# A change to a kernel

A Trainium2 kernel in Tile for eight cores. Each change is traced through the code before it is run; then its result is given, and at the end why.

## The inputs

From the reference program:

~~~python
kernel_name = 'mk_xattn_ffn_d1_seqx_r4_040e11'
~~~

The reference program's inputs, by name, type and shape, before any split over the cores:

~~~text
x: bfloat16 [128, 128, 256]
ctx_1024: bfloat16 [128, 128, 256]
L0_xattn_Wq: bfloat16 [256, 256]
L0_xattn_bq: bfloat16 [256]
L0_xattn_Wk: bfloat16 [256, 256]
L0_xattn_bk: bfloat16 [256]
L0_xattn_Wv: bfloat16 [256, 256]
L0_xattn_bv: bfloat16 [256]
L0_xattn_Wo: bfloat16 [256, 256]
L0_xattn_bo: bfloat16 [256]
L0_ffn_router_w: bfloat16 [32, 256]
L0_ffn_router_b: bfloat16 [32]
L0_ffn_weights1: bfloat16 [32, 256, 64]
L0_ffn_bias1: bfloat16 [32, 64]
L0_ffn_weights2: bfloat16 [32, 64, 256]
L0_ffn_bias2: bfloat16 [32, 256]
~~~

## The kernel

This version passes the check below. Parts that the changes do not touch are left out, as marked.

~~~python
import contextlib
import numpy as np
import ml_dtypes
import concourse.bass as bass
import concourse.tile as tile
from concourse import mybir
from concourse.libnrt import PhysicalAddress
from concourse.replica_groups import get_dma_mask_from_physical, logical_to_physical_core_id
BF = mybir.dt.bfloat16
F32 = mybir.dt.float32
I32 = mybir.dt.int32
AF = mybir.ActivationFunctionType
ALU = mybir.AluOpType
AX = mybir.AxisListType
P = 128
T = 16
D = 256
E = 32
G = 4
PHASES = ((0, 12, 128), (12, 16, 64))
XROWS = 8192
ALLC = ("core_a", "core_b", "hbm")
def input_shard_spec():
    return {"x": (ALLC, None, None), "ctx_1024": (ALLC, None, None)}
def _np_bf(a):
    return np.ascontiguousarray(np.asarray(a, dtype=np.float32).astype(ml_dtypes.bfloat16))
def kernel(tc, ins, outs):
    nc = tc.nc
    out = outs[0]
    x, ctx = ins["x"], ins["ctx_1024"]
    ident_d = nc.inline_tensor(_np_bf(np.eye(P)), name="c_ident")
    tri_d = nc.inline_tensor(_np_bf(np.triu(np.ones((P, P)), 1)), name="c_tri")
    par = (np.arange(P) // 16) % 2
    mask_d = nc.inline_tensor(np.stack([par == 0, par == 1], 1).astype(np.float32), name="c_mask")
    sel = np.zeros((P, P), np.float32)
    sel[0] = 1
    sel[64] = 1
    sel_d = nc.inline_tensor(_np_bf(sel), name="c_sel")
    sel64 = np.zeros((P, P), np.float32)
    sel64[0, :64] = 1
    sel64[64, 64:] = 1
    sel64_d = nc.inline_tensor(_np_bf(sel64), name="c_sel64")
    eb = np.stack([np.arange(E) * 128, np.arange(E) * 64])
    ebase_d = nc.inline_tensor(np.tile(eb[None], (P, 1, 1)).astype(np.float32), name="c_ebase")
    with (
        tc.sbuf_pool(name="const", bufs=1) as ap,
        tc.sbuf_pool(name="wk", bufs=2) as wk,
        contextlib.ExitStack() as px_,
    ):
        psS = px_.enter_context(tc.psum_pool(name="psS", bufs=2))
        psA = px_.enter_context(tc.psum_pool(name="psA", bufs=1))
        psM = px_.enter_context(tc.psum_pool(name="psM", bufs=3))
        xs = [nc.dram_tensor("xs_scratch%d" % k, (XROWS, D), BF) for k in range(2)]
        ys = [nc.dram_tensor("ys_scratch%d" % k, (XROWS, D), BF) for k in range(2)]
        ident = ap.tile([P, P], BF, name="ident")
        tri = ap.tile([P, P], BF, name="tri")
        ones = ap.tile([P, P], BF, name="ones")
        selt = ap.tile([P, P], BF, name="selt")
        selt64 = ap.tile([P, P], BF, name="selt64")
        mask = ap.tile([P, 2], F32, name="mask")
        ebase = ap.tile([P, 2, E], F32, name="ebase")
        w1 = ap.tile([P, E, 2, 64], BF, name="w1")
        w2 = ap.tile([P, 16, D], BF, name="w2")
        b2p = ap.tile([P, 16, D], BF, name="b2p")
        b1t = ap.tile([P, 16], F32, name="b1t")
        b1b = ap.tile([P, 16], BF, name="b1b")
        x2 = ap.tile([P, T, D], BF, name="x2")
        destf = ap.tile([P, T], F32, name="destf")
        desti = ap.tile([P, T], I32, name="desti")
        land = [ap.tile([P, 7, G * D], BF, name="land%d" % g) for g in range(4)]
        x_sb = ap.tile([P, T, D], BF, name="x_sb")
        c_sb = ap.tile([P, T, D], BF, name="c_sb")
        zt = ap.tile([P, 4 * D], BF, name="zt")
        nc.sync.dma_start(ident[:], ident_d[:, :])
        wsb = {}
        for n in ("Wq", "Wk", "Wv", "Wo"):
            wsb[n] = ap.tile([P, 2, D], BF, name="w_" + n)
        def ldw(eng, n):
            eng.dma_start(wsb[n][:], ins["L0_xattn_" + n][:, :].rearrange("(k p) d -> p k d", p=P))
        def ldx(g, n=G):
            s = slice(g * G, g * G + n)
            nc.sync.dma_start(x_sb[:, s, :], x[s, :, :].rearrange("b p d -> p b d"))
        def ldc(g, n=G):
            s = slice(g * G, g * G + n)
            nc.scalar.dma_start(c_sb[:, s, :], ctx[s, :, :].rearrange("b p d -> p b d"))
# ... lines 86 to 90 left out
        rw_sb = ap.tile([E, D], BF, name="rw_sb")
        nc.scalar.dma_start(rw_sb[:], ins["L0_ffn_router_w"][:, :])
        cols = {}
        cbt = ap.tile([P, 4, 2], BF, name="cbt")
        cft = ap.tile([P, 4, 2], F32, name="cft")
# ... lines 96 to 100 left out
        bo_bc = ap.tile([P, D], BF, name="bo_bc")
# ... lines 102 to 108 left out
        rb_bc = ap.tile([P, E], BF, name="rb_bc")
        nc.sync.dma_start(rb_bc[:], ins["L0_ffn_router_b"][:].partition_broadcast(P))
        nc.gpsimd.dma_start(tri[:], tri_d[:, :])
        nc.gpsimd.dma_start(ebase[:], ebase_d[:, :, :])
        mh = ap.tile([P, T], F32, name="mh")
        nc.vector.memset(mh[:], -0.5)
        warm = ap.tile([P, 1], F32, name="warm")
# ... lines 116 to 118 left out
        V = ap.tile([P, T, 16, 17], BF, name="V")
        nc.vector.memset(V[:, :, :, 16:17], 1.0)
        R = ap.tile([P, T + 2, E], BF, name="R")
        nc.vector.memset(R[:], 0.0)
        def late_loads():
            for k, n in ((0, 8), (1, 4)):
                nc.sync.dma_start(
                    xs[k][0 : n * 512, :].rearrange("(q p f) d -> p q (f d)", p=P, f=4),
                    zt[:].unsqueeze(1).to_broadcast([P, n, 4 * D]),
                )
            nc.sync.dma_start(w1[:], ins["L0_ffn_weights1"][:, :, :].rearrange("e (p k) h -> p e k h", k=2))
            for q in range(2):
                nc.sync.dma_start(
                    w2[64 * q : 64 * q + 64, :, :],
                    ins["L0_ffn_weights2"][:, :, :].rearrange("(j q) h d -> q h j d", q=2)[q],
                )
                nc.sync.dma_start(
                    b2p[64 * q : 64 * q + 1, :, :],
                    ins["L0_ffn_bias2"][:, :].rearrange("(j q) d -> q j d", q=2)[q : q + 1],
                )
                nc.sync.dma_start(
                    b1b[64 * q : 64 * q + 64, :],
                    ins["L0_ffn_bias1"][:, :].rearrange("(j q) h -> q h j", q=2)[q],
                )
            nc.sync.dma_start(selt[:], sel_d[:, :])
            nc.sync.dma_start(selt64[:], sel64_d[:, :])
        wqT = ap.tile([P, 2, D], BF, name="wqT")
        wkT = ap.tile([P, 2, D], BF, name="wkT")
        wvT = ap.tile([P, 2, D], BF, name="wvT")
        woR = ap.tile([P, 2, D + E], BF, name="woR")
        rwT = ap.tile([P, 2, 2, E], BF, name="rwT")
        bop = ap.tile([P, D + E], BF, name="bop")
        bof = ap.tile([P, D + E], F32, name="bof")
        sel2 = ap.tile([P, P], BF, name="sel2")
# ... lines 153 to 156 left out
        rbf = ap.tile([P, E], F32, name="rbf")
        bqs = ap.tile([P, 2], F32, name="bqs")
        Z = ap.tile([P, T, E], F32, name="Z")
        mv1 = ap.tile([P, T, 2], F32, name="mv1")
        mv2 = ap.tile([P, T, 2], F32, name="mv2")
        rs1 = ap.tile([P, T], F32, name="rs1")
        sd1 = ap.tile([P, T], F32, name="sd1")
        nm1 = ap.tile([P, T], F32, name="nm1")
        rs2 = ap.tile([P, T], F32, name="rs2")
        sd2 = ap.tile([P, T], F32, name="sd2")
        nm2 = ap.tile([P, T], F32, name="nm2")
        M = ap.tile([P, T, E], BF, name="M")
        recs = ap.tile([P, T, 16], F32, name="recs")
        badi = ap.tile([P, 1], I32, name="badi")
        def mm(shape, dt):
            return psM.tile(shape, dt, name="mm")
        gb = [dict() for _ in range(4)]
        def ln1_stats(t):
            st = wk.tile([P, 6], F32, name="st")
            nc.vector.bn_stats(st[:], x_sb[:, t, :])
            nc.vector.bn_aggr(mv1[:, t, :], st[:])
        def ln1_a(g):
            ts = slice(g * G, g * G + G)
            ve = wk.tile([P, G], F32, name="ve1")
            nc.vector.tensor_scalar(ve[:], mv1[:, ts, 1], 1e-5, None, ALU.add)
            nc.vector.tensor_scalar(nm1[:, ts], mv1[:, ts, 0], -1.0, None, ALU.mult)
            nc.gpsimd.tensor_tensor(rs1[:, ts], ve[:], mh[:, 0:G], ALU.pow)
        def ln1_b(g):
            ts = slice(g * G, g * G + G)
            eng = nc.vector if g < 2 else nc.gpsimd
            eng.tensor_tensor(nm1[:, ts], nm1[:, ts], rs1[:, ts], ALU.mult)
            gb[g]["xn"] = wk.tile([P, G, D], BF, name="xn")
            for i in range(G):
                t = g * G + i
                eng.tensor_scalar(gb[g]["xn"][:, i, :], x_sb[:, t, :], rs1[:, t : t + 1], nm1[:, t : t + 1], ALU.mult, ALU.add)
        def ln1_c(g):
            ts = slice(g * G, g * G + G)
            nc.vector.scalar_tensor_tensor(sd1[:, ts], mv1[:, ts, 1], 1e-5, rs1[:, ts], ALU.add, ALU.mult)
        def tr(g, nm):
            src = gb[g]["xn"][:] if nm == "xnT" else c_sb[:, g * G : g * G + G, :]
            pt = mm([P, 2, G, P], BF)
            for dk in range(2):
                for i in range(G):
                    nc.tensor.transpose(pt[:, dk, i, :], src[:, i, dk * P : dk * P + P], ident[:])
            d = wk.tile([P, 2, G * P], BF, name=nm, bufs=3 if nm == "xnT" else 2)
            nc.vector.tensor_copy(d[:], pt[:].rearrange("p k a b -> p k (a b)"))
            gb[g][nm] = d
        def qk_mm(g, p):
            b = gb[g]
            if p == 0:
                b["qT"] = wk.tile([P, 2, 512], BF, name="qT")
                b["kT"] = [wk.tile([P, 2, 512], BF, name="kT%d" % q) for q in range(2)]
            pk = mm([P, 512], F32)
            for dk in range(2):
                nc.tensor.matmul(pk[:], wkT[:, dk, p * P : p * P + P], b["cT"][:, dk, :], start=dk == 0, stop=dk == 1)
            pq = mm([P, 512], F32)
            for dk in range(2):
                nc.tensor.matmul(pq[:], wqT[:, dk, p * P : p * P + P], b["xnT"][:, dk, :], start=dk == 0, stop=dk == 1)
            b["pk"], b["pq"] = pk, pq
        def qk_act(g, p):
            b = gb[g]
            kk = wk.tile([P, 512], BF, name="kk")
            nc.scalar.activation(kk[:], b["pk"][:], AF.Identity, bias=cols["bk"][:, p : p + 1])
            nc.scalar.activation(b["qT"][:, p, :], b["pq"][:], AF.Identity, bias=bqs[:, p : p + 1])
            b["kk"] = kk
        def qk_dve(g, p):
            b = gb[g]
            for q in range(2):
                nc.vector.tensor_scalar(b["kT"][q][:, p, :], b["kk"][:], mask[:, q : q + 1], None, ALU.mult)
        def vz_mm(g, a0):
            b = gb[g]
            pv = mm([P, 2, D], F32)
            for a in range(2):
                i = a0 * 2 + a
                for dk in range(2):
                    nc.tensor.matmul(pv[:, a, :], b["cT"][:, dk, i * P : i * P + P], wvT[:, dk, :], start=dk == 0, stop=dk == 1)
            b["pv%d" % a0] = pv
        def vz_act(g, a0):
            t = g * G + a0 * 2
            nc.scalar.copy(V[:, t : t + 2, :, 0:16], gb[g]["pv%d" % a0][:].rearrange("p a (h e) -> p a h e", e=16))
        PTs = {}
        def scores(t, rr):
# ... lines 239 to 241 left out
            if rr == 0:
                PTs[t] = wk.tile([P, 4, 512], BF, name="PT", bufs=3)
            ps = psS.tile([P, 2, 512], F32, name="S")
# ... lines 245 to 257 left out
        def av_mm(t):
            PT = PTs.pop(t)
            av = avt[t][0]
            for r in range(4):
                for pp in range(2):
                    for q in range(2):
                        h = 8 * pp + 2 * r + q
                        c0 = (pp * 2 + q) * P
                        nc.tensor.matmul(av[:, h, :], PT[:, r, c0 : c0 + P], V[:, t, h, :], start=True, stop=True)
        def av_dve(t):
            av = avt[t][0]
            rec = recs[:, t, :]
            nc.vector.reciprocal(rec, av[:, :, 16])
            att = wk.tile([P, 16, 16], BF, name="att")
            nc.vector.tensor_tensor(att[:], av[:, :, 0:16], rec.unsqueeze(2).to_broadcast([P, 16, 16]), ALU.mult)
            atts[t] = att
        aTs = {}
        def o1_mm(t, pt):
            af = atts.pop(t)[:].rearrange("p a b -> p (a b)")
            for dk in range(2):
                nc.tensor.transpose(pt[:, dk, :], af[:, dk * P : dk * P + P], ident[:])
        def o1_dve(t, pt):
            aT = wk.tile([P, 2, P], BF, name="aT")
            nc.vector.tensor_copy(aT[:], pt)
            aTs[t] = aT
        def a_tile(ta, to):
            bank = psA.tile([P, 512], F32, name="av")
            if ta is not None:
                avt[ta] = (bank[:, 0:272].rearrange("p (h e) -> p h e", e=17),)
            return bank[:, 384:512].bitcast(BF).rearrange("p (k c) -> p k c", c=P)
        pos = {}
        def by_pe(t):
            return True
        def pre(g):
            for i in range(G):
                t = g * G + i
                if not by_pe(t):
                    xp = wk.tile([P, D], F32, name="xp", bufs=4)
                    nc.gpsimd.tensor_tensor(xp[:], x_sb[:, t, :], bof[:, 0:D], ALU.add)
                    gb[g][i] = xp
# ... lines 298 to 317 left out
        def o2_act(t):
            if by_pe(t):
                nc.scalar.copy(x2[:, t, :], pos[t][:, 0:D])
        def o2_dve(t):
            po = pos[t]
            g, i = divmod(t, G)
            if not by_pe(t):
                nc.vector.tensor_tensor(x2[:, t, :], po[:, 0:D], gb[g].pop(i)[:], ALU.add)
            zt_ = wk.tile([P, E], F32, name="zt_")
            nc.vector.tensor_copy(zt_[:], po[:, D : D + E])
            nc.vector.scalar_tensor_tensor(Z[:, t, :], po[:, 288:320], sd1[:, t : t + 1], zt_[:], ALU.mult, ALU.add)
            st2 = wk.tile([P, 6], F32, name="st2")
            nc.vector.bn_stats(st2[:], x2[:, t, :])
            nc.vector.bn_aggr(mv2[:, t, :], st2[:])
        def phase_of(g):
            for k, (a, b_, c) in enumerate(PHASES):
                if a <= g * G < b_:
                    return k
        def r1a(g):
            ts = slice(g * G, g * G + G)
            ve = wk.tile([P, G], F32, name="ve2")
            nc.vector.tensor_scalar(ve[:], mv2[:, ts, 1], 1e-5, None, ALU.add)
            nc.vector.tensor_scalar(nm2[:, ts], mv2[:, ts, 0], -1.0, None, ALU.mult)
            nc.gpsimd.tensor_tensor(rs2[:, ts], ve[:], mh[:, 0:G], ALU.pow)
            nc.gpsimd.tensor_tensor(nm2[:, ts], nm2[:, ts], rs2[:, ts], ALU.mult)
            gb[g]["xn2"] = wk.tile([P, G, D], BF, name="xn2")
            for i in range(G):
                t = g * G + i
                eng = nc.vector if g == 3 and i % 2 else nc.gpsimd
                eng.tensor_scalar(gb[g]["xn2"][:, i, :], x2[:, t, :], rs2[:, t : t + 1], nm2[:, t : t + 1], ALU.mult, ALU.add)
        def r1b(g):
            ts = slice(g * G, g * G + G)
            val = wk.tile([P, G, E], F32, name="val")
            nc.vector.tensor_tensor(val[:], Z[:, ts, :], rs2[:, ts].unsqueeze(2).to_broadcast([P, G, E]), ALU.mult)
            nc.vector.tensor_tensor(val[:], val[:], rbf[:].unsqueeze(1).to_broadcast([P, G, E]), ALU.add)
            mx = wk.tile([P, G], F32, name="mx")
            nc.vector.tensor_reduce(mx[:], val[:], AX.X, ALU.max)
            nc.vector.tensor_tensor(M[:, ts, :], val[:], mx[:].unsqueeze(2).to_broadcast([P, G, E]), ALU.is_ge)
        def r2a(g):
            ts = slice(g * G, g * G + G)
            k = phase_of(g)
            first = g * G == PHASES[k][0]
            prt = pos[g * G + 6] if g < 3 else mm([P, 512], F32)
            prk = prt[:, 320 : 320 + G * E].rearrange("p (a b) -> p a b", b=E)
            nc.tensor.matmul(prk, tri[:], M[:, ts, :], start=True, stop=False)
            for d in range(1, G):
                nc.tensor.matmul(prk[:, d:, :], ones[:], M[:, g * G : g * G + G - d, :], start=False, stop=first and d == G - 1)
            prev = range(PHASES[k][0] // G, g)
            for g0 in prev:
                nc.tensor.matmul(prk, ones[:], R[:, g0, :].unsqueeze(1).to_broadcast([P, G, E]), start=False, stop=g0 == prev[-1])
            gb[g]["prk"] = prk
        def r2d(g):
            ts = slice(g * G, g * G + G)
            k = phase_of(g)
            prk = gb[g]["prk"]
            rk = wk.tile([P, G, E], F32, name="rk")
            nc.vector.tensor_tensor(rk[:], prk, ebase[:, k, :].unsqueeze(1).to_broadcast([P, G, E]), ALU.add)
            nc.vector.tensor_tensor(rk[:], rk[:], M[:, ts, :], ALU.mult)
            nc.vector.tensor_reduce(destf[:, ts], rk[:], AX.X, ALU.add)
            nc.vector.tensor_scalar(desti[:, ts], destf[:, ts], 0.0, float(XROWS - 1), ALU.max, ALU.min)
        def r2b(g):
            b = gb[g]
            k = phase_of(g)
            for i in range(G):
                t = g * G + i
                sc = nc.gpsimd.indirect_dma_start(
                    out=xs[k][:, :], out_offset=bass.IndirectOffsetOnAxis(ap=desti[:, t : t + 1], axis=0),
                    in_=b["xn2"][:, i, :], in_offset=None,
                )
                tc.declare_no_dep(sc.ins, group="scat%d" % k, reason="rows are disjoint")
                tc.add_to_no_dep_group("scat%d" % k, sc.ins)
        def r2c(g):
            ts = slice(g * G, g * G + G)
            with nc.allow_low_precision("counts up to 4 are exact"):
                nc.vector.tensor_reduce(R[:, g, :], M[:, ts, :].rearrange("p t e -> p e t"), AX.X, ALU.add)
        mo = {}
        def m_load(k, ch):
            cap = PHASES[k][2]
            base = 0
            rows = slice(base + ch * 512, base + ch * 512 + 512)
            xe = (c_sb if k == 1 or ch < 4 else x_sb)[:, 4 * (ch % 4) : 4 * (ch % 4) + 4, :]
            nc.sync.dma_start(xe, xs[k][rows, :].rearrange("(e s) d -> s e d", s=P))
            mo[k, ch] = [xe, rows]
        def m_tr(k, ch):
            xe = mo[k, ch][0]
            px = psX.tile([P, 4, 2, P], BF, name="px")
            xr = xe.rearrange("p e (d k) -> p e k d", k=2)
            for e in range(4):
                for kk in range(2):
                    nc.tensor.transpose(px[:, e, kk, :], xr[:, e, kk, :], ident[:])
            xT = wk.tile([P, 4, 2, P], BF, name="xT")
            nc.vector.tensor_copy(xT[:], px[:])
            mo[k, ch][0] = xT
        def m_g1(k, ch):
            xT = mo[k, ch][0]
            if PHASES[k][2] == 128:
                ph = psH.tile([P, 2, P], F32, name="ph")
                hs = wk.tile([P, 2, P], BF, name="hs", bufs=3)
                for jj in range(2):
                    for q in range(2):
                        e = 2 * jj + q
                        for kk in range(2):
                            nc.tensor.matmul(
                                ph[64 * q : 64 * q + 64, jj, :], w1[:, ch * 4 + e, kk, :], xT[:, e, kk, :],
                                start=kk == 0, stop=kk == 1, tile_position=(0, 64 * q),
                            )
                for jj in range(2):
                    j = ch * 2 + jj
                    nc.scalar.activation(hs[:, jj, :], ph[:, jj, :], AF.Relu, bias=b1t[:, j : j + 1])
            else:
                ph = psH.tile([P, 4, 64], F32, name="ph")
                hs = wk.tile([P, 4, 64], BF, name="hs64", bufs=3)
                for jj in range(4):
                    for q in range(2):
                        for kk in range(2):
                            nc.tensor.matmul(
                                ph[64 * q : 64 * q + 64, jj, :], w1[:, ch * 8 + 2 * jj + q, kk, :], xT[:, jj, kk, 64 * q : 64 * q + 64],
                                start=kk == 0, stop=kk == 1, tile_position=(0, 64 * q),
                            )
                for jj in range(4):
                    j = ch * 4 + jj
                    nc.scalar.activation(hs[:, jj, :], ph[:, jj, :], AF.Relu, bias=b1t[:, j : j + 1])
            mo[k, ch][0] = hs
        def m_g2(k, ch):
            hs, rows = mo.pop((k, ch))
            yt = [wk.tile([P, 2, D], BF, name="yt%d" % q) for q in range(2)]
            py = [psY.tile([P, 2, D], F32, name="py") for _ in range(2)]
            if PHASES[k][2] == 128:
                for jj in range(2):
                    j = ch * 2 + jj
                    for st_ in range(2):
                        for q in range(2):
                            rs = slice(64 * q, 64 * q + 64)
                            lh = hs[rs, jj, :] if st_ == 0 else selt[rs, :]
                            rh = w2 if st_ == 0 else b2p
                            nc.tensor.matmul(py[q][:, jj, :], lh, rh[rs, j, :], start=st_ == 0, stop=st_ == 1, tile_position=(64 * q, 0))
            else:
                for hf in range(2):
                    for jj in range(2):
                        j = ch * 4 + hf * 2 + jj
                        for st_ in range(2):
                            for q in range(2):
                                rs = slice(64 * q, 64 * q + 64)
                                lh = hs[rs, hf * 2 + jj, :] if st_ == 0 else selt64[rs, rs]
                                rh = w2 if st_ == 0 else b2p
                                nc.tensor.matmul(py[hf][rs, jj, :], lh, rh[rs, j, :], start=st_ == 0, stop=st_ == 1, tile_position=(64 * q, 64 * q))
            nc.scalar.activation(yt[0][:], py[0][:], AF.Relu)
            nc.vector.tensor_scalar(yt[1][:], py[1][:], 0.0, None, ALU.max)
            yd = ys[k][rows, :].rearrange("(e s) d -> s e d", s=P)
            for q in range(2):
                sl = slice(q, 4, 2) if PHASES[k][2] == 128 else slice(2 * q, 2 * q + 2)
                (nc.scalar if q == 0 else nc.sync).dma_start(yd[:, sl, :], yt[q][:])
        def gather(t):
            yg = wk.tile([P, D], BF, name="yg", bufs=4)
            nc.gpsimd.indirect_dma_start(
                out=yg[:], out_offset=None, in_=ys[phase_of(t // G)][:, :],
                in_offset=bass.IndirectOffsetOnAxis(ap=desti[:, t : t + 1], axis=0),
            )
            nc.vector.tensor_tensor(x2[:, t, :], yg[:], x2[:, t, :], ALU.add)
        def guard_a():
            rmx = wk.tile([P, 2], F32, name="rmx", bufs=1)
            nc.vector.tensor_reduce(rmx[:, 0:1], recs[:].rearrange("p t h -> p (t h)"), AX.X, ALU.max)
            nc.vector.tensor_reduce(rmx[:, 1:2], recs[:].rearrange("p t h -> p (t h)"), AX.X, ALU.min)
            f1 = wk.tile([P, 1], F32, name="f1", bufs=1)
            nc.vector.tensor_scalar(f1[:], rmx[:, 0:1], 1e25, None, ALU.is_gt)
            fb = wk.tile([P, 1], BF, name="fb", bufs=1)
            nc.vector.scalar_tensor_tensor(fb[:], rmx[:, 1:2], 1e-25, f1[:], ALU.is_lt, ALU.add)
            pc = psY.tile([P, 512], F32, name="py")
            nc.tensor.matmul(pc[:, 0:1], ones[:], fb[:], start=True, stop=True)
            for k in range(2):
                gs = range(PHASES[k][0] // G, PHASES[k][1] // G)
                for g in gs:
                    nc.tensor.matmul(pc[:, 32 + 32 * k : 64 + 32 * k], ones[:], R[:, g, :], start=g == gs[0], stop=g == gs[-1])
            cs = wk.tile([P, 4], F32, name="cs", bufs=1)
            for k in range(2):
                nc.vector.tensor_reduce(cs[:, k : k + 1], pc[:, 32 + 32 * k : 64 + 32 * k], AX.X, ALU.max)
            nc.vector.tensor_reduce(cs[:, 2:3], pc[:, 32:96], AX.X, ALU.add)
            b = wk.tile([P, 3], F32, name="bb", bufs=1)
            nc.vector.tensor_scalar(b[:, 0:1], cs[:, 0:1], float(PHASES[0][2]), None, ALU.is_gt)
            nc.vector.scalar_tensor_tensor(b[:, 1:2], cs[:, 1:2], float(PHASES[1][2]), b[:, 0:1], ALU.is_gt, ALU.add)
            nc.vector.scalar_tensor_tensor(b[:, 2:3], cs[:, 2:3], float(T * P), b[:, 1:2], ALU.not_equal, ALU.add)
            nc.vector.tensor_tensor(badi[:], b[:, 2:3], pc[:, 0:1], ALU.add)
        def guard_b():
            bad = nc.values_load(badi[0:1, 0:1], min_val=0, max_val=1024, skip_runtime_bounds_check_because="a sum of 131 flags")
            with tc.If(bad > 0):
                slow()
        def slow():
# ... lines 505 to 510 left out
            big3 = wk.tile([P, 4, 512], BF, name="PT", bufs=3)[:].rearrange("p a b -> p (a b)")
            places = {
                "sm": big3[:, 0:1024].bitcast(F32), "pr": big3[:, 1024:1536], "PT": big3[:, 1536:2048],
                "H": wk.tile([P, 4, 512], BF, name="PT", bufs=3)[:].rearrange("p a b -> p (a b)"),
                "selB": wk.tile([P, 4, 512], BF, name="PT", bufs=3)[0:E].rearrange("p a b -> p (a b)"),
            }
            def w(shape, dt, n):
                if n not in carved:
                    size = int(np.prod(shape[1:]))
                    if n in places:
                        fl = places[n][:, 0:size]
                    elif size >= 200:
                        fl = vf[0 : shape[0], at[0] : at[0] + size]
                        at[0] += size
                    else:
                        return wk.tile(shape, dt, name="sl_" + n, bufs=1)
                    if len(shape) == 3:
                        fl = fl.rearrange("p (a b) -> p a b", b=shape[2])
                    elif len(shape) == 4:
                        fl = fl.rearrange("p (a b c) -> p a b c", b=shape[2], c=shape[3])
                    carved[n] = fl
                return carved[n]
# ... lines 533 to 549 left out
            def bank():
                return psY.tile([P, 512], F32, name="py")
            def tposed(srcs, n):
                px = psX.tile([P, 4, 2, P], BF, name="px")
                for k, s in enumerate(srcs):
                    nc.tensor.transpose(px[:, 0, k, :], s, ident[:])
                d = w([P, 2, P], BF, n)
                nc.vector.tensor_copy(d[:], px[:, 0, :, :])
                return d
            selB = w([E, E, 64], BF, "selB")
            nc.vector.tensor_copy(selB[:], ident[0:E, 0:E].unsqueeze(2).to_broadcast([E, E, 64]))
            with tc.For_i(0, T, 1) as t:
# ... lines 562 to 590 left out
                for r in range(4):
# ... lines 592 to 604 left out
                    px = psX.tile([P, 4, 2, P], BF, name="px")
                    for c in range(4):
                        nc.tensor.transpose(px[:, c, 0, :], pr[:, c, :], ident[:])
                    PT = w([P, 4, P], BF, "PT")
# ... lines 609 to 630 left out
                nc.vector.tensor_copy(lg[:, 0, :], po[:, D : D + E])
                nc.vector.scalar_tensor_tensor(lg[:, 1, :], po[:, 288:320], sda[:], lg[:, 0, :], ALU.mult, ALU.add)
                xm2 = w([P, D], BF, "xm2")
                rsb, _ = ln(xm[:], xm2[:], "2")
                nc.vector.scalar_tensor_tensor(lg[:, 0, :], lg[:, 1, :], rsb[:], rbf[:], ALU.mult, ALU.add)
                top = w([P, 2], F32, "top")
                nc.vector.tensor_reduce(top[:, 0:1], lg[:, 0, :], AX.X, ALU.max)
                first = w([P, E], F32, "first")
                nc.vector.tensor_scalar(first[:], ebase[:, 0, :], -1.0, 4096.0, ALU.mult, ALU.add)
                nc.vector.scalar_tensor_tensor(lg[:, 1, :], lg[:, 0, :], top[:, 0:1], first[:], ALU.is_ge, ALU.mult)
                nc.vector.tensor_reduce(top[:, 1:2], lg[:, 1, :], AX.X, ALU.max)
                oh = w([P, E], BF, "oh")
                nc.vector.tensor_scalar(oh[:], lg[:, 1, :], top[:, 1:2], None, ALU.is_equal)
                px = psX.tile([P, 4, 2, P], BF, name="px")
                nc.tensor.transpose(px[0:E, 0, 0, :], oh[:], ident[:])
                ohT = w([E, P], BF, "ohT")
                nc.vector.tensor_copy(ohT[:], px[0:E, 0, 0, :])
                xr = xm2[:].rearrange("p (d k) -> p k d", k=2)
                x2T = tposed([xr[:, 0, :], xr[:, 1, :]], "x2T")
                H = w([P, 16, P], BF, "H")
                for q in range(4):
                    ph = bank()
                    for c in range(4):
                        j = 4 * q + c
                        for hf in range(2):
                            for k in range(2):
                                nc.tensor.matmul(
# ... lines 658 to 669 left out
                for j in range(16):
                    nc.tensor.matmul(py[:, 0:D], H[:, j, :], w2[:, j, :], start=j == 0, stop=False)
                nc.tensor.matmul(py[:, 0:D], ohT[:], b2t[:], start=False, stop=True)
                nc.vector.scalar_tensor_tensor(x2[:, bass.ds(t, 1), :], py[:, 0:D].unsqueeze(1), 0.0, xm[:].unsqueeze(1), ALU.max, ALU.add)
        def store0(g):
            nc.scalar.dma_start(
                out[g * G : g * G + G, :, :].rearrange("b p d -> p b d"), x2[:, g * G : g * G + G, :]
            )
        with tc.collective(replica_groups=[list(range(8))], shared_outs=[l[:] for l in land], sems=4) as cc:
            def send(g):
                for arm in tc.SwitchCoreId([mybir.EngineType.Pool, mybir.EngineType.SP], n=128):
                    r = arm.logical % 8
                    if r == 0:
                        if g == 0:
                            cc.wait_entry_barrier(synchronizes=[l[:] for l in land])
                        nc.sync.dma_start(
                            out[g * G : g * G + G, :, :].rearrange("b p d -> p b d"), x2[:, g * G : g * G + G, :]
                        )
                        cc.wait_inc(cc.sems[g], _expected(arm), acquire=[land[g][:]])
                        for rr in range(1, 8):
                            nc.sync.dma_start(
                                out[rr * T + g * G : rr * T + g * G + G, :, :].rearrange("b p d -> p b d"),
                                land[g][:, rr - 1, :].rearrange("p (b d) -> p b d", d=D),
                            )
                    else:
                        pa, mk = _target(arm)
                        cc.remote_dma(
                            land[g][:, r - 1, :], x2[:, g * G : g * G + G, :].rearrange("p b d -> p (b d)"),
                            remote_sem=cc.sems[g], pid=pa.pnc, routing_id=pa.rid, dma_engine_mask=mk,
                        )
# ... lines 700 to 704 left out
            def wtr(n, dst, sc):
                pt = mm([P, 2, D], BF)
                for dk in range(2):
                    for ok in range(2):
                        nc.tensor.transpose(pt[:, dk, ok * P : ok * P + P], wsb[n][:, ok, dk * P : dk * P + P], ident[:])
                nc.scalar.activation(dst, pt[:], AF.Copy, scale=sc)
# ... lines 711 to 729 left out
            def prep_o():
                wtr("Wo", woR[:, :, 0:D], 1.0)
                rsum = ap.tile([E, 1], F32, name="rsum")
                nc.vector.tensor_reduce(rsum[:], rw_sb[:], AX.X, ALU.add)
                nc.vector.tensor_scalar(rsum[:], rsum[:], 1.0 / D, None, ALU.mult)
                rwc = ap.tile([E, D], F32, name="rwc")
                nc.vector.tensor_scalar(rwc[:], rw_sb[:], rsum[:], None, ALU.subtract)
                rwh = ap.tile([E, 2, D], BF, name="rwh")
# ... lines 738 to 745 left out
            def prep_o2():
# ... lines 747 to 752 left out
                bvb = ap.tile([P, 2, P], BF, name="bvb")
                bob = ap.tile([P, 2, P], BF, name="bob")
# ... lines 755 to 768 left out
                bl = ap.tile([P, D + E], BF, name="bl")
                nc.vector.tensor_copy(bl[32:33, :], bof[32:33, :])
                nc.vector.tensor_tensor(bop[32:33, :], bof[32:33, :], bl[32:33, :], ALU.subtract)
            NS = T + 16
            FP = {t: [] for t in range(-1, NS)}
            FA = {t: [] for t in range(-1, NS)}
            FD = {t: [] for t in range(-1, NS)}
            FQ = {t: [] for t in range(-1, NS)}
            FE = {t: [] for t in range(-1, NS)}
            FP[0] += [lambda: vz_mm(0, 0), lambda: vz_act(0, 0), lambda: vz_mm(0, 1), lambda: vz_act(0, 1)]
            FD[0] += [lambda: ln1_c(0)]
            for g in range(3):
# ... lines 781 to 788 left out
                FD[s0 + 3] += [lambda n=n: qk_dve(n, 1)]
                FP[s0 + 3] += [lambda n=n: vz_mm(n, 0), lambda n=n: vz_mm(n, 1)]
                FA[s0 + 4] += [lambda n=n: vz_act(n, 0), lambda n=n: vz_act(n, 1)]
                FD[s0 + 1] += [lambda n=n: ln1_c(n)]
                FQ[s0 + 4] += [lambda n=n: pre(n)]
            for i in range(4):
                FD[i // 2].append(lambda i=i: ln1_stats(8 + i))
                FD[2 + i].append(lambda i=i: ln1_stats(12 + i))
            FD[1].append(lambda: ln1_a(2))
            FQ[2].append(lambda: ln1_b(2))
            FD[5].append(lambda: ln1_a(3))
            FQ[6].append(lambda: ln1_b(3))
            FP[1].append(prep_o)
            FP[2].insert(0, prep_o2)
            FQ[1].append(lambda: pre(0))
            FD[1].append(late_loads)
            FD[8].append(lambda: nc.vector.tensor_copy(b1t[:], b1b[:]))
            F0 = {t: [] for t in range(NS)}
            for g in range(4):
                b = g * G + 7
                FD[b].insert(0, lambda g=g: r1a(g))
                FD[b + 1].insert(0, lambda g=g: r1b(g))
                FP[b + 2].insert(0, lambda g=g: r2a(g))
                FD[b + 2] += [lambda g=g: r2d(g), lambda g=g: r2c(g)]
                FQ[b + 2].append(lambda g=g: r2b(g))
            for t in range(T + 6):
                for f in F0[t]:
                    f()
                for f in FA[t]:
                    f()
                if t < T:
                    scores(t, 0)
                ta = t - 1 if 1 <= t <= T else None
                to = t - 2 if 2 <= t <= T + 1 else None
                if ta is not None or to is not None:
                    pt = a_tile(ta, to)
                if ta is not None:
                    av_mm(ta)
                if to is not None:
                    o1_mm(to, pt)
                if t < T:
                    scores(t, 1)
                if ta is not None:
                    av_dve(ta)
                if to is not None:
# ... lines 834 to 836 left out
                if 3 <= t <= T + 2:
                    o2_mm(t - 3)
                    o2_act(t - 3)
                for f in FP[t]:
                    f()
                for f in FD[t]:
                    f()
                for f in FE[t]:
                    f()
                for f in FQ[t]:
                    f()
            px_.close()
            psX = px_.enter_context(tc.psum_pool(name="psX", bufs=2))
            psH = px_.enter_context(tc.psum_pool(name="psH", bufs=2))
            psY = px_.enter_context(tc.psum_pool(name="psY", bufs=4))
            seq = [(0, c) for c in range(8)] + [(1, c) for c in range(4)]
            n = len(seq)
            guard_a()
            guard_b()
            for c in range(8):
                m_load(*seq[c])
            for c in range(n + 4):
                if 4 <= c < 8:
                    m_load(*seq[c + 4])
                if c < n:
                    m_tr(*seq[c])
                if 1 <= c <= n:
                    m_g1(*seq[c - 1])
                if 3 <= c <= n + 2:
                    m_g2(*seq[c - 3])
            for g in range(4):
                for i in range(G):
                    gather(g * G + i)
                send(g)
            ctx_m.__exit__(None, None, None)
def _phys(arm, rank):
    base = arm.logical - arm.logical % 8
    return logical_to_physical_core_id(base + rank, arm.node_id_4, trn_type="TRN2")
def _target(arm):
    ph = _phys(arm, 0)
    return PhysicalAddress.from_phys(ph, node_id=arm.node_id_4), get_dma_mask_from_physical(arm.pa.phys, ph)
def _expected(arm):
    me = arm.pa.phys
    return sum(bin(get_dma_mask_from_physical(_phys(arm, rr), me)).count("1") for rr in range(1, 8))
~~~

## The check

Each version is built for the chip and then run in the instruction-level simulator with its race detector on. The run must end, and the outputs must be finite and agree with the reference within bounds. A version can fail by a data race, a semaphore race, a deadlock, NaN or inf, wrong values, a read of memory that it has not written, or a refusal by the build. The simulator fills memory that was never written with NaN and refuses most reads of bytes that still belong to an earlier tile. Tile gives a tile its slot at its first write; tiles of one tag take their slots in the order in which the code first writes them, while other ready work may be reordered; a deadlock over slots is found when the kernel is built. The race detector takes semaphore waits and drains, with what follows from them, as order. Queue order serves between TensorE's matmuls and transposes, except in the row-tile case below; on another engine it does not order a compute instruction's write after an earlier compute instruction's read, whatever the distance. It also counts as data races, when nothing orders them, two engines on one PSUM bank and 32-partition quadrant, reads included; two matmuls from different row tiles of one tiling mode into one bank and quadrant; and two Pool instructions in which different Q7 cores both read or both write the same 16 partitions, the cores being counted from each operand's start partition. A wait on an engine's compute instruction covers its earlier compute instructions. Most reads of SBUF or PSUM bytes last written under another tensor's name are refused, padding included.

## Change 1, to the kernel above

~~~diff
--- before.py
+++ after.py
@@ -17,7 +17,7 @@
 D = 256
 E = 32
 G = 4
-PHASES = ((0, 12, 128), (12, 16, 64))
+PHASES = ((0, 8, 128), (8, 16, 128))
 XROWS = 8192
 ALLC = ("core_a", "core_b", "hbm")
 def input_shard_spec():
@@ -40,7 +40,8 @@
     sel64[0, :64] = 1
     sel64[64, 64:] = 1
     sel64_d = nc.inline_tensor(_np_bf(sel64), name="c_sel64")
-    eb = np.stack([np.arange(E) * 128, np.arange(E) * 64])
+    ev = np.arange(E)
+    eb = np.stack([128 * (ev // 4 * 4 + ev % 2 * 2 + ev // 2 % 2), 128 * ev])
     ebase_d = nc.inline_tensor(np.tile(eb[None], (P, 1, 1)).astype(np.float32), name="c_ebase")
     with (
         tc.sbuf_pool(name="const", bufs=1) as ap,
@@ -121,7 +122,7 @@
         R = ap.tile([P, T + 2, E], BF, name="R")
         nc.vector.memset(R[:], 0.0)
         def late_loads():
-            for k, n in ((0, 8), (1, 4)):
+            for k, n in ((0, 8), (1, 8)):
                 nc.sync.dma_start(
                     xs[k][0 : n * 512, :].rearrange("(q p f) d -> p q (f d)", p=P, f=4),
                     zt[:].unsqueeze(1).to_broadcast([P, n, 4 * D]),
@@ -333,6 +334,11 @@
             for k, (a, b_, c) in enumerate(PHASES):
                 if a <= g * G < b_:
                     return k
+        def r1x(g):
+            for i in range(G):
+                t = g * G + i
+                eng = nc.vector if g == 3 and i % 2 else nc.gpsimd
+                eng.tensor_scalar(gb[g]["xn2"][:, i, :], x2[:, t, :], rs2[:, t : t + 1], nm2[:, t : t + 1], ALU.mult, ALU.add)
         def r1a(g):
             ts = slice(g * G, g * G + G)
             ve = wk.tile([P, G], F32, name="ve2")
@@ -341,10 +347,8 @@
             nc.gpsimd.tensor_tensor(rs2[:, ts], ve[:], mh[:, 0:G], ALU.pow)
             nc.gpsimd.tensor_tensor(nm2[:, ts], nm2[:, ts], rs2[:, ts], ALU.mult)
             gb[g]["xn2"] = wk.tile([P, G, D], BF, name="xn2")
-            for i in range(G):
-                t = g * G + i
-                eng = nc.vector if g == 3 and i % 2 else nc.gpsimd
-                eng.tensor_scalar(gb[g]["xn2"][:, i, :], x2[:, t, :], rs2[:, t : t + 1], nm2[:, t : t + 1], ALU.mult, ALU.add)
+            if g < 3:
+                r1x(g)
         def r1b(g):
             ts = slice(g * G, g * G + G)
             val = wk.tile([P, G, E], F32, name="val")
@@ -357,7 +361,7 @@
             ts = slice(g * G, g * G + G)
             k = phase_of(g)
             first = g * G == PHASES[k][0]
-            prt = pos[g * G + 6] if g < 3 else mm([P, 512], F32)
+            prt = pos[g * G + 6] if g < 3 else psX.tile([P, 512], F32, name="px")
             prk = prt[:, 320 : 320 + G * E].rearrange("p (a b) -> p a b", b=E)
             nc.tensor.matmul(prk, tri[:], M[:, ts, :], start=True, stop=False)
             for d in range(1, G):
@@ -371,14 +375,14 @@
             k = phase_of(g)
             prk = gb[g]["prk"]
             rk = wk.tile([P, G, E], F32, name="rk")
-            nc.vector.tensor_tensor(rk[:], prk, ebase[:, k, :].unsqueeze(1).to_broadcast([P, G, E]), ALU.add)
+            nc.vector.tensor_tensor(rk[:], prk, ebase[:, 0, :].unsqueeze(1).to_broadcast([P, G, E]), ALU.add)
             nc.vector.tensor_tensor(rk[:], rk[:], M[:, ts, :], ALU.mult)
             nc.vector.tensor_reduce(destf[:, ts], rk[:], AX.X, ALU.add)
             nc.vector.tensor_scalar(desti[:, ts], destf[:, ts], 0.0, float(XROWS - 1), ALU.max, ALU.min)
-        def r2b(g):
+        def r2b(g, lo=0, hi=G):
             b = gb[g]
             k = phase_of(g)
-            for i in range(G):
+            for i in range(lo, hi):
                 t = g * G + i
                 sc = nc.gpsimd.indirect_dma_start(
                     out=xs[k][:, :], out_offset=bass.IndirectOffsetOnAxis(ap=desti[:, t : t + 1], axis=0),
@@ -392,10 +396,8 @@
                 nc.vector.tensor_reduce(R[:, g, :], M[:, ts, :].rearrange("p t e -> p e t"), AX.X, ALU.add)
         mo = {}
         def m_load(k, ch):
-            cap = PHASES[k][2]
-            base = 0
-            rows = slice(base + ch * 512, base + ch * 512 + 512)
-            xe = (c_sb if k == 1 or ch < 4 else x_sb)[:, 4 * (ch % 4) : 4 * (ch % 4) + 4, :]
+            rows = slice(ch * 512, ch * 512 + 512)
+            xe = (c_sb if ch < 4 else x_sb)[:, 4 * (ch % 4) : 4 * (ch % 4) + 4, :]
             nc.sync.dma_start(xe, xs[k][rows, :].rearrange("(e s) d -> s e d", s=P))
             mo[k, ch] = [xe, rows]
         def m_tr(k, ch):
@@ -410,70 +412,50 @@
             mo[k, ch][0] = xT
         def m_g1(k, ch):
             xT = mo[k, ch][0]
-            if PHASES[k][2] == 128:
-                ph = psH.tile([P, 2, P], F32, name="ph")
-                hs = wk.tile([P, 2, P], BF, name="hs", bufs=3)
-                for jj in range(2):
-                    for q in range(2):
-                        e = 2 * jj + q
-                        for kk in range(2):
-                            nc.tensor.matmul(
-                                ph[64 * q : 64 * q + 64, jj, :], w1[:, ch * 4 + e, kk, :], xT[:, e, kk, :],
-                                start=kk == 0, stop=kk == 1, tile_position=(0, 64 * q),
-                            )
-                for jj in range(2):
-                    j = ch * 2 + jj
-                    nc.scalar.activation(hs[:, jj, :], ph[:, jj, :], AF.Relu, bias=b1t[:, j : j + 1])
-            else:
-                ph = psH.tile([P, 4, 64], F32, name="ph")
-                hs = wk.tile([P, 4, 64], BF, name="hs64", bufs=3)
-                for jj in range(4):
-                    for q in range(2):
-                        for kk in range(2):
-                            nc.tensor.matmul(
-                                ph[64 * q : 64 * q + 64, jj, :], w1[:, ch * 8 + 2 * jj + q, kk, :], xT[:, jj, kk, 64 * q : 64 * q + 64],
-                                start=kk == 0, stop=kk == 1, tile_position=(0, 64 * q),
-                            )
-                for jj in range(4):
-                    j = ch * 4 + jj
-                    nc.scalar.activation(hs[:, jj, :], ph[:, jj, :], AF.Relu, bias=b1t[:, j : j + 1])
+            ph = psH.tile([P, 2, P], F32, name="ph")
+            hs = wk.tile([P, 2, P], BF, name="hs", bufs=3)
+            for jj in range(2):
+                for q in range(2):
+                    for kk in range(2):
+                        nc.tensor.matmul(
+                            ph[64 * q : 64 * q + 64, jj, :], w1[:, ch * 4 + 2 * jj + q, kk, :], xT[:, 2 * q + jj, kk, :],
+                            start=kk == 0, stop=kk == 1, tile_position=(0, 64 * q),
+                        )
+            for jj in range(2):
+                j = ch * 2 + jj
+                nc.scalar.activation(hs[:, jj, :], ph[:, jj, :], AF.Relu, bias=b1t[:, j : j + 1])
             mo[k, ch][0] = hs
         def m_g2(k, ch):
             hs, rows = mo.pop((k, ch))
-            yt = [wk.tile([P, 2, D], BF, name="yt%d" % q) for q in range(2)]
+            if k == 1:
+                yt = (c_sb if ch < 4 else x_sb)[:, 4 * (ch % 4) : 4 * (ch % 4) + 4, :]
+            else:
+                yt = wk.tile([P, 4, D], BF, name="yt", bufs=4)[:]
             py = [psY.tile([P, 2, D], F32, name="py") for _ in range(2)]
-            if PHASES[k][2] == 128:
-                for jj in range(2):
-                    j = ch * 2 + jj
-                    for st_ in range(2):
-                        for q in range(2):
-                            rs = slice(64 * q, 64 * q + 64)
-                            lh = hs[rs, jj, :] if st_ == 0 else selt[rs, :]
-                            rh = w2 if st_ == 0 else b2p
-                            nc.tensor.matmul(py[q][:, jj, :], lh, rh[rs, j, :], start=st_ == 0, stop=st_ == 1, tile_position=(64 * q, 0))
-            else:
-                for hf in range(2):
-                    for jj in range(2):
-                        j = ch * 4 + hf * 2 + jj
-                        for st_ in range(2):
-                            for q in range(2):
-                                rs = slice(64 * q, 64 * q + 64)
-                                lh = hs[rs, hf * 2 + jj, :] if st_ == 0 else selt64[rs, rs]
-                                rh = w2 if st_ == 0 else b2p
-                                nc.tensor.matmul(py[hf][rs, jj, :], lh, rh[rs, j, :], start=st_ == 0, stop=st_ == 1, tile_position=(64 * q, 64 * q))
-            nc.scalar.activation(yt[0][:], py[0][:], AF.Relu)
-            nc.vector.tensor_scalar(yt[1][:], py[1][:], 0.0, None, ALU.max)
-            yd = ys[k][rows, :].rearrange("(e s) d -> s e d", s=P)
-            for q in range(2):
-                sl = slice(q, 4, 2) if PHASES[k][2] == 128 else slice(2 * q, 2 * q + 2)
-                (nc.scalar if q == 0 else nc.sync).dma_start(yd[:, sl, :], yt[q][:])
+            for jj in range(2):
+                j = ch * 2 + jj
+                for st_ in range(2):
+                    for q in range(2):
+                        rs = slice(64 * q, 64 * q + 64)
+                        lh = hs[rs, jj, :] if st_ == 0 else selt[rs, :]
+                        rh = w2 if st_ == 0 else b2p
+                        nc.tensor.matmul(py[q][:, jj, :], lh, rh[rs, j, :], start=st_ == 0, stop=st_ == 1, tile_position=(64 * q, 0))
+            nc.scalar.activation(yt[:, 0:2, :], py[0][:], AF.Relu)
+            nc.vector.tensor_scalar(yt[:, 2:4, :], py[1][:], 0.0, None, ALU.max)
+            yts.append((nc.gpsimd if k == 1 else nc.sync, ys[k][rows, :].rearrange("(e s) d -> s e d", s=P), yt))
+        yts = []
+        def m_st():
+            while yts:
+                eng, d, y = yts.pop(0)
+                eng.dma_start(d, y)
+        vf = V[:].rearrange("p t h e -> p (t h e)")
         def gather(t):
-            yg = wk.tile([P, D], BF, name="yg", bufs=4)
             nc.gpsimd.indirect_dma_start(
-                out=yg[:], out_offset=None, in_=ys[phase_of(t // G)][:, :],
+                out=vf[:, t * D : t * D + D], out_offset=None, in_=ys[phase_of(t // G)][:, :],
                 in_offset=bass.IndirectOffsetOnAxis(ap=desti[:, t : t + 1], axis=0),
             )
-            nc.vector.tensor_tensor(x2[:, t, :], yg[:], x2[:, t, :], ALU.add)
+        def gadd(t):
+            nc.vector.tensor_tensor(x2[:, t, :], vf[:, t * D : t * D + D], x2[:, t, :], ALU.add)
         def guard_a():
             rmx = wk.tile([P, 2], F32, name="rmx", bufs=1)
             nc.vector.tensor_reduce(rmx[:, 0:1], recs[:].rearrange("p t h -> p (t h)"), AX.X, ALU.max)
@@ -636,7 +618,7 @@
                 top = w([P, 2], F32, "top")
                 nc.vector.tensor_reduce(top[:, 0:1], lg[:, 0, :], AX.X, ALU.max)
                 first = w([P, E], F32, "first")
-                nc.vector.tensor_scalar(first[:], ebase[:, 0, :], -1.0, 4096.0, ALU.mult, ALU.add)
+                nc.vector.tensor_scalar(first[:], ebase[:, 1, :], -1.0, 4096.0, ALU.mult, ALU.add)
                 nc.vector.scalar_tensor_tensor(lg[:, 1, :], lg[:, 0, :], top[:, 0:1], first[:], ALU.is_ge, ALU.mult)
                 nc.vector.tensor_reduce(top[:, 1:2], lg[:, 1, :], AX.X, ALU.max)
                 oh = w([P, E], BF, "oh")
@@ -686,10 +668,10 @@
                             out[g * G : g * G + G, :, :].rearrange("b p d -> p b d"), x2[:, g * G : g * G + G, :]
                         )
                         cc.wait_inc(cc.sems[g], _expected(arm), acquire=[land[g][:]])
-                        for rr in range(1, 8):
+                        for b in range(G):
                             nc.sync.dma_start(
-                                out[rr * T + g * G : rr * T + g * G + G, :, :].rearrange("b p d -> p b d"),
-                                land[g][:, rr - 1, :].rearrange("p (b d) -> p b d", d=D),
+                                out[:, :, :].rearrange("(r t) p d -> t p r d", r=8)[g * G + b, :, 1:8, :],
+                                land[g][:, :, b * D : b * D + D],
                             )
                     else:
                         pa, mk = _target(arm)
@@ -804,14 +786,18 @@
             FD[1].append(late_loads)
             FD[8].append(lambda: nc.vector.tensor_copy(b1t[:], b1b[:]))
             F0 = {t: [] for t in range(NS)}
+            for c in range(7):
+                FQ[14].append(lambda c=c: m_load(0, c))
+            FQ[T + 3].append(lambda: m_load(0, 7))
             for g in range(4):
                 b = g * G + 7
                 FD[b].insert(0, lambda g=g: r1a(g))
-                FD[b + 1].insert(0, lambda g=g: r1b(g))
-                FP[b + 2].insert(0, lambda g=g: r2a(g))
-                FD[b + 2] += [lambda g=g: r2d(g), lambda g=g: r2c(g)]
-                FQ[b + 2].append(lambda g=g: r2b(g))
-            for t in range(T + 6):
+                if g < 3:
+                    FD[b + 1].insert(0, lambda g=g: r1b(g))
+                    FP[b + 2].insert(0, lambda g=g: r2a(g))
+                    FD[b + 2] += [lambda g=g: r2d(g), lambda g=g: r2c(g)]
+                    FQ[b + 2].append(lambda g=g: r2b(g, 0, 2 if g == 2 else G))
+            for t in range(T + 4):
                 for f in F0[t]:
                     f()
                 for f in FA[t]:
@@ -849,24 +835,49 @@
             psX = px_.enter_context(tc.psum_pool(name="psX", bufs=2))
             psH = px_.enter_context(tc.psum_pool(name="psH", bufs=2))
             psY = px_.enter_context(tc.psum_pool(name="psY", bufs=4))
-            seq = [(0, c) for c in range(8)] + [(1, c) for c in range(4)]
-            n = len(seq)
+            def it(k, c):
+                if c < 8:
+                    m_tr(k, c)
+                if 1 <= c <= 8:
+                    m_g1(k, c - 1)
+                if 3 <= c <= 10:
+                    m_g2(k, c - 3)
+                    if k == 0:
+                        m_st()
+            it(0, 0)
+            r1x(3)
+            r2b(2, 2)
+            r1b(3)
+            it(0, 1)
+            r2a(3)
+            it(0, 2)
+            r2d(3)
+            r2c(3)
+            r2b(3)
+            it(0, 3)
             guard_a()
+            for c in range(4, 11):
+                it(0, c)
             guard_b()
             for c in range(8):
-                m_load(*seq[c])
-            for c in range(n + 4):
-                if 4 <= c < 8:
-                    m_load(*seq[c + 4])
-                if c < n:
-                    m_tr(*seq[c])
-                if 1 <= c <= n:
-                    m_g1(*seq[c - 1])
-                if 3 <= c <= n + 2:
-                    m_g2(*seq[c - 3])
-            for g in range(4):
+                m_load(1, c)
+            for t in range(8):
+                gather(t)
+            for c in range(11):
+                if c == 6:
+                    send(0)
+                it(1, c)
+                if 2 <= c <= 9:
+                    gadd(c - 2)
+                if c >= 6:
+                    m_st()
+            send(1)
+            m_st()
+            for g in range(2, 4):
                 for i in range(G):
                     gather(g * G + i)
+                for i in range(G):
+                    gadd(g * G + i)
                 send(g)
             ctx_m.__exit__(None, None, None)
 def _phys(arm, rank):
~~~

### Trace

1. Hunks in order.
   - PHASES: two phases of 8 tiles, both with cap 128.
   - `eb`: row 0 permutes slots inside each four, row 1 is 128*e.
   - `late_loads`: xs[1] is zeroed over 4096 rows.
   - `r1x`: the xn2 scaling is split off, deferred for g=3.
   - `r2a`: g=3 takes its bank from psX, tag "px".
   - `r2d`: `ebase[:, 0]` for both phases.
   - `r2b`: takes a range.
   - `m_load`, `m_g1`, `m_g2`: one form only. Output goes to tag "yt" (4 slots) or to c_sb/x_sb, and stores are queued in `yts`.
   - `gather`: lands in V's bytes through `vf`, and the add becomes `gadd`.
   - `slow`: reads `ebase[:, 1]`.
   - `send`: four DMAs by batch instead of seven by rank.
   - Main loop: `m_load(0, c)` moved inside, loop ends at t=19, group 3's routing and guards interleaved with phase 0, sends interleaved with phase 1.

2. Does the slot permutation agree everywhere? For local expert e=2*jj+q, `ev % 2 * 2 + ev // 2 % 2` gives 2q+jj: experts 0,1,2,3 go to slots 0,2,1,3. `m_g1` pairs `w1[:, ch*4+2*jj+q]` with `xT[:, 2*q+jj]`. In `m_g2`, `py[q][:, jj]` goes to `yt[:, 0:2]` for q=0 and `yt[:, 2:4]` for q=1, again slot 2q+jj. w2 row block q, column j=2ch+jj is expert 4ch+2jj+q. The store "(e s) d -> s e d" writes slots in order, so `desti` finds the same row on the way back. `slow` needs first-expert order, and `ebase[:, 1]` is the old row.

3. Are the ranks right? g=0: `first`, stop falls at d=3. g=1: prev=[0]. g=2: 8==8, `first`, prev empty. g=3: prev=range(2,3)=[2], stop on it. R[:,2] comes from `r2c(2)` at t=17, before `r2a(3)`. Destinations stay under 4096 while counts are at most 128, and the zero fill (n=8) covers exactly 4096 rows. 1024 tokens over 32 experts average 32, so an overflow into `slow` is unlikely. Row disjointness within "scat1" holds under the same condition.

4. Do the early loads overwrite something still wanted? At t=14 `m_load(0,0..3)` writes all of c_sb. `scores(12)` needs group 3's kT, made from cT, so c_sb was read by then. Loads 4..6 write x_sb[:,0:12]. `o2_mm` is left out; if it reads x_sb[:,t], o2_mm(11) is traced at t=14, ahead of FQ[14]. Load 7 writes x_sb[:,12:16] in FQ[19], after o2_mm(15) at t=18. xs[0] needs r2b(0) at 9 and r2b(1) at 13, both earlier. Tile orders the WAR and RAW pairs, since they are traced in that order.

5. Does ending at t=19 drop work? r1a(3) sits in FD[19]. Groups 0..2 end at FQ[17], and FQ[19] holds the last load. r1a(3) ran at the same index before and needs mv2 of tile 15, so the statistics are traced by then. Group 3's later pieces are called explicitly after the pools change.

6. Does "px" with two slots stall? First writes: px0 in it(0,0), px1 in it(0,1), px2 in `r2a(3)`, px3 in it(0,2), px4 in it(0,3). px3 needs px1's copy, already issued. px4 needs px3's copy, issued in it(0,2). No cycle. A [P,512] F32 tile is 2 KiB, as [P,4,2,P] BF is, one bank each; the `r2d` read and a following transpose use different banks. `r2d` reads columns 320..447, which the tri matmul wrote whole.

7. xn2 has two slots: group 3's takes group 1's, first written in `r1x(3)`; group 1's scatters issued at t=13. `r2b(2, 2)` still reads group 2's slot. `r1x(3)` reads x2[:,12:16] before any `gadd` changes it.

8. The other rings. hs (3): m_g1(c-1) reuses the slot m_g2(c-4) read one iteration earlier. xT (2): xT(c) reuses xT(c-2), consumed in iteration c-1. py (4): two per m_g2, and `pc` in `guard_a` takes one and is read at once. yt (4) is stored in the same iteration. Row tiles q=0 and q=1 write different banks, `py[0]` and `py[1]`; ACT reads one and DVE the other. On accumulation the Trainium skill's PSUM page says a starting matmul clears the bank's written bits, not data; jj=0 has finished both of its matmuls before jj=1 starts, so nothing is lost.

9. Can yt in c_sb/x_sb clobber input? m_tr(1,ch) reads chunk ch three iterations before m_g2(1,ch) writes it, and all eight `m_load(1, c)` are traced before phase 1. Each chunk is its own slice, stored only once and never reloaded.

10. Space: yt grows from 4 to 8 KiB; yg (2 KiB) and hs64 (1.5 KiB) go. Net about +0.5 KiB, and the full total cannot be formed.

11. `vf`: V holds 16*16*17 = 4352 elements per partition; t=15 ends at 4096. Same tensor name, last read by av_mm(15) at t=16. `slow` also carves from `vf`, but is traced earlier, in `guard_b`. Each gadd(t) follows its own gather. ys[0] is fully written by eight stores before gather(0).

12. Sends. At c=6, gadd(0..3) ran at c=2..5, so send(0) has final data; gadd(4..7) end at c=9, before send(1). On rank 0, SP waits for peers inside send(0). Does anything on the peers' path need rank 0's SP? Phase 1 stores go through `nc.gpsimd`, and phase 1 loads on SP are issued earlier. Peers only issue remote DMAs. sems[g] remains one per group.
    `m_st` from c=6 drains chunks 0..3 and then one per trip, with c=10 emptying the list. The last call is empty. Gathers 8..15 follow all ys[1] stores.

13. Output DMA: "(r t) p d -> t p r d" at t=g*G+b, r 1..7 gives [128,7,256]; `land[g][:, :, b*D : b*D+D]` matches, index 0 being rank 1. 8*16=128 rows in `out`.

14. `guard_b` now comes after x_sb and c_sb are overwritten. Whether `slow` reads them is in lines left out; it runs only when `bad > 0`, which the drawn data should not reach. guard_a's R ranges are 0..1 and 2..3, all written by `r2c(3)` before it.

15. Weighing: no fault was found. The riskiest new access is m_load(0,6) over x_sb[:,8:12] in the same trip as o2_mm(11), closed by `for f in FQ[t]` running after `o2_mm(t - 3)`. Remaining doubt lies in unseen `slow` lines and the interleaved core switches. The forecast is a pass.

Verdict before the run: it passes the check (chance of passing: 80 in 100).

### Result

The version passed the check.

## Why change 1 passed

A near version deadlocked:

~~~text
concourse.bass_interp.DeadlockException: Deadlock detected!
Tile yt_2925 (needed by I-2936, InstActivation from kernel.py::440) is waiting for a slot of tag 'yt' (without tag= or offset=, a tile's tag is its name) of pool 'wk' (bufs=4); all of that tag's slots are held by yt_2552, yt_2589, yt_2626, yt_2888.
Tile py_2966 (needed by I-2968, InstMatmult from kernel.py::439) is waiting for a slot of tag 'py' (without tag= or offset=, a tile's tag is its name) of pool 'psY' (bufs=4); all of that tag's slots are held by py_2926, py_2927, py_2952, py_2953.
If the tiles on a line above must be live at the same time, raise bufs= for their tag or give some of them another tag.
[cut]
~~~

From that version to this one:

~~~diff
--- before.py
+++ after.py
@@ -428,5 +428,8 @@
         def m_g2(k, ch):
             hs, rows = mo.pop((k, ch))
-            yt = wk.tile([P, 4, D], BF, name="yt", bufs=4)
+            if k == 1:
+                yt = (c_sb if ch < 4 else x_sb)[:, 4 * (ch % 4) : 4 * (ch % 4) + 4, :]
+            else:
+                yt = wk.tile([P, 4, D], BF, name="yt", bufs=4)[:]
             py = [psY.tile([P, 2, D], F32, name="py") for _ in range(2)]
             for jj in range(2):
@@ -445,5 +448,5 @@
             while yts:
                 eng, d, y = yts.pop(0)
-                eng.dma_start(d, y[:])
+                eng.dma_start(d, y)
         vf = V[:].rearrange("p t h e -> p (t h e)")
         def gather(t):
@@ -867,4 +870,6 @@
                 if 2 <= c <= 9:
                     gadd(c - 2)
+                if c >= 6:
+                    m_st()
             send(1)
             m_st()
~~~

The easiest break was a shortage of slots for the phase 1 outputs. `m_g2` only appends its store to `yts`, and `it` calls `m_st()` only for `k == 0`. A `yt` slot is freed only after the tile's last accessor, its store. This rule comes from Tile; the message says that a fifth tile waits while four others hold all the slots.

In the near version phase 1 took `yt` from the four-slot ring too, and its only `m_st()` stood after `send(1)`. Eight chunks therefore needed slots before the first store. The message fits: the holders yt_2552, yt_2589 and yt_2626 are likely chunks 0 to 2 (37 apart), and yt_2888, after the gap left by `send(0)`, chunk 3. yt_2925 is likely chunk 4, at c=7. py_2966 waits because chunks 4 and 5 hold all four `py` banks, their readers (one activation and one `tensor_scalar` each) being stuck. The stores likely could not be moved earlier because the switch in `send(1)` stands between; the message does not name that link.

Here phase 1 writes `c_sb`/`x_sb`, so it takes no `yt` slot, and `if c >= 6:` with `m_st()` drains from c=6. By the printed order either edit alone would avoid the shortage; not run. Phase 0 is safe because its store follows in the same `it`.

On a chip. No chip run of this version is shown, and a pass in the simulator leaves that open.

The trace in hindsight. Steps 8, 9 and 12 hold the deciding facts. In step 8, "stored in the same iteration" covers phase 0, the only user of `yt`. Step 9 shows that each phase 1 chunk has a slice of its own, transposed three trips before it is rewritten. Step 12 counts the drain correctly: chunk 3 at c=6 and chunk 7 at c=10. The trace never said that eight deferred stores against four slots would stall, so it closed the risk without naming it. Steps 4 and 15 leaned on the left-out `o2_mm`, and step 14 on the left-out lines of `slow`. The pass settles the early loads in the simulator, but not the values `slow` would give if `bad > 0`.

To carry over. When stores are queued in a list and issued later, count how many tiles of the source's tag are first written before the first store is issued, and compare that with `bufs`, above all where a switch block stands between.
